# A change to a kernel

A Trainium2 kernel in raw Bass. Each change is traced through the code before it is run; then its result is given, and at the end why.

## The inputs

The reference program's inputs, by name, type and shape:

~~~text
r_bottom_output: float32 [2048, 128]
ids: int32 [2048, 26]
tbl_0: float32 [1000, 128]
tbl_1: float32 [1250, 128]
tbl_2: float32 [1250, 128]
tbl_3: float32 [1250, 128]
tbl_4: float32 [1250, 128]
tbl_5: float32 [1000, 128]
tbl_6: float32 [1250, 128]
tbl_7: float32 [1000, 128]
tbl_8: float32 [1250, 128]
tbl_9: float32 [125000, 128]
tbl_10: float32 [12500, 128]
tbl_11: float32 [1000, 128]
tbl_12: float32 [1250, 128]
tbl_13: float32 [1000, 128]
tbl_14: float32 [1000, 128]
tbl_15: float32 [1000, 128]
tbl_16: float32 [12500, 128]
tbl_17: float32 [1250, 128]
tbl_18: float32 [1000, 128]
tbl_19: float32 [12500, 128]
tbl_20: float32 [1250, 128]
tbl_21: float32 [12500, 128]
tbl_22: float32 [1250, 128]
tbl_23: float32 [1000, 128]
tbl_24: float32 [12500, 128]
tbl_25: float32 [1000, 128]
W_top1: float32 [479, 512]
b_top1: float32 [512]
W_top2: float32 [512, 256]
b_top2: float32 [256]
W_top3: float32 [256, 1]
~~~

## The kernel

This version passes the check below.

~~~python
from contextlib import ExitStack
import numpy as np
import concourse.bass as bass
from concourse import mybir
F32 = mybir.dt.float32
F16 = mybir.dt.float16
BF16 = mybir.dt.bfloat16
I32 = mybir.dt.int32
ALU = mybir.AluOpType
ACT = mybir.ActivationFunctionType
P = 128
BATCH = 2048
D = 128
NTAB = 26
NF = NTAB + 1
FP = 32
TILES = BATCH // P
TB = 2
BLOCKS = TILES // TB
NB = TB * P
S = 4
Q = P // S
QB = TB * Q
UQ = 16
UNITS = Q // UQ
K = (NF - 1) // 2
FC = 9
PC = FC * K
NC = NF // FC
GW = NF + K
H1, H2 = 512, 256
V = 1000
VP = 125
VC = V // VP
SPLIT = 3
PICKABLE = [0, 5, 7, 11, 13, 14, 15]
TABLE_AT = [f for f in range(NTAB) if f not in PICKABLE] + PICKABLE
X = len(PICKABLE)
X0 = NF - X
FIRST_PICK = [X0 + 1, X0]
ORDER = [0] + [f + 1 for f in TABLE_AT]
def cut(start, sizes, end):
    out = []
    for n in sizes:
        out.append(range(start, start + n))
        start += n
    assert start == end
    return out
ROWS = [cut(0, [4, 4, 4, 4, 4, 1], FIRST_PICK[0]), cut(0, [4, 4, 4, 4, 3, 1], FIRST_PICK[1])]
PICKS = [cut(FIRST_PICK[0], [2, 2, 2], NF), cut(FIRST_PICK[1], [3, 2, 2], NF)]
NR, NP = 6, 3
CUT_ORDER = list(range(1, X)) + [0]
STEPS = [("pick", 0, 0), ("gram", 1, 0), ("rows", 0, 0), ("gram", 1, 1), ("rows", 0, 1), ("pick", 0, 1),
         ("rows", 0, 2), ("pick", 0, 2), ("rows", 0, 3), ("pick", 1, 0), ("rows", 0, 4), ("rows", 0, 5),
         ("pick", 1, 1), ("gram", 0, 0), ("rows", 1, 0), ("gram", 0, 1), ("rows", 1, 1), ("dense", 1),
         ("rows", 1, 2), ("pick", 1, 2), ("rows", 1, 3), ("dense", 2), ("rows", 1, 4), ("rows", 1, 5), ("dense", 3)]
LAST_STEPS = [("pick", 0, 0), ("gram", 1, 0), ("rows", 0, 0), ("gram", 1, 1), ("rows", 0, 1), ("pick", 0, 1),
              ("rows", 0, 2), ("pick", 0, 2), ("rows", 0, 3), ("pick", 1, 0), ("rows", 0, 4), ("rows", 0, 5),
              ("pick", 1, 1), ("gram", 0, 0), ("gram", 0, 1), ("rows", 1, 0), ("rows", 1, 1), ("dense", 1),
              ("bottom", 0), ("rows", 1, 2), ("pick", 1, 2), ("dense", 2), ("rows", 1, 3), ("dense", 3),
              ("dense", 1, 0), ("rows", 1, 4), ("dense", 2, 0), ("dense", 3, 0), ("rows", 1, 5)]
GROUP_AT = {step: n for n, step in enumerate(s for s in STEPS if s[0] in ("pick", "rows"))}
GROUPS = len(GROUP_AT)
RING = 3
assert GROUPS % RING == 0
assert list(GROUP_AT) == [s for s in LAST_STEPS if s[0] in ("pick", "rows")]
ROWS_END = [GROUP_AT["rows", t, NR - 1] + 1 for t in range(TB)]
PICKS_END = [max(GROUP_AT["pick", t, g] for g in range(NP)) + 1 for t in range(TB)]
TILE_START = [min(n for s, n in GROUP_AT.items() if s[1] == t) for t in range(TB)]
TILE_END = [max(n for s, n in GROUP_AT.items() if s[1] == t) + 1 for t in range(TB)]
MLP = 7
RUNS = BLOCKS + 1
SP_SAMPLES, POOL_SAMPLES = range(0, 3), range(3, S)
def pair_rows():
    rows = []
    for f in range(NF):
        for k in range(1, K + 1):
            a, b = sorted((ORDER[f], ORDER[(f + k) % NF]))
            rows.append(a * NF - a * (a + 1) // 2 + b - a - 1)
    return rows
def wait(eng, sem, value):
    if isinstance(value, int) and value <= 0:
        return
    eng.wait_ge(sem, value)
def tower(nc, bottom, idx_rows, idx_cols, tables, w1p, w1b, b1, w2, b2, w3, consts, out):
    with ExitStack() as ctx:
        def sb(name, shape, dt=F32):
            return ctx.enter_context(nc.sbuf_tensor(name, shape, dt))
        def sem(name):
            return ctx.enter_context(nc.semaphore(name))
        const = sb("const", [P, P + VC])
        ident = const[:, 0:P]
        w1p_sb = sb("w1p_sb", [PC, NC, H1])
        w1b_sb = sb("w1b_sb", [P, H1])
        w2_sb = sb("w2_sb", [P, H1 // P, H2])
        w3_sb = sb("w3_sb", [P, H2 // P])
        b1_sb = sb("b1_sb", [P, H1 // P])
        b2_sb = sb("b2_sb", [P, H2 // P])
        parts = sb("parts", [VP, X, SPLIT, VC, D], BF16)
        raw = [sb(f"raw{n}", [VP, VC, D]) for n in range(2)]
        idx = [sb(f"idx{t}", [P, FIRST_PICK[0] - 1], I32) for t in range(TB)]
        rows = [sb(f"rows{t}", [P, FIRST_PICK[t], D]) for t in range(TB)]
        ids32 = [sb(f"ids32_{t}", [P, X * P], I32) for t in range(TB)]
        ids16 = [sb(f"ids16_{t}", [P, X * P], F16) for t in range(TB)]
        onehot = [sb(f"onehot{t}", [VP, VC, X * P], BF16) for t in range(TB)]
        feat = [sb(f"feat{t}", [P, Q, S, FP]) for t in range(TB)]
        gram = sb("gram", [P, NF, QB])
        gram_last = gram[:, :, :].rearrange("p g q -> p (g q)").rearrange("p (t g q) -> p t g q", t=TB, g=NF)
        pairs = sb("pairs", [PC, NC, S, QB])
        pairs_last = pairs[:, :, :, :].rearrange("p c s q -> p (c s q)")\
            .rearrange("p (t c s q) -> p t c s q", t=TB, c=NC, s=S)
        botT = sb("botT", [P, S, TB, Q])
        h1 = sb("h1", [P, H1 // P, NB])
        h2 = sb("h2", [P, H2 // P, NB])
        y = sb("y", [1, BLOCKS, NB])
        scratch = nc.dram_tensor("scratch", (BLOCKS - 1, P, GW, QB), F32, kind="Internal").ap()
        scratch_last = nc.dram_tensor("scratch_last", (TB, P, GW, Q), F32, kind="Internal").ap()
        turn_ps = ctx.enter_context(nc.psum_tensor("turn_ps", [P, RING, 4, P], F32))
        gram_ps = ctx.enter_context(nc.psum_tensor("gram_ps", [P, 2, 512], F32))
        mlp_ps = ctx.enter_context(nc.psum_tensor("mlp_ps", [P, 2, 2, NB], F32))
        const_in = sem("const_in")
        weights_in = sem("weights_in")
        raw_in = [sem(f"raw_in{n}") for n in range(2)]
        split = sem("split")
        part_lo = sem("part_lo")
        pad_zero = sem("pad_zero")
        idx_in = [sem(f"idx_in{t}") for t in range(TB)]
        bottom_in = [sem(f"bottom_in{t}") for t in range(TB)]
        ids_in = [sem(f"ids_in{t}") for t in range(TB)]
        gathered = [[sem(f"gathered{t}_{k}") for k in range(NR)] for t in range(TB)]
        tile_open = sem("tile_open")
        group_done = sem("group_done")
        group_out = sem("group_out")
        ids_fp16 = sem("ids_fp16")
        onehot_done = sem("onehot_done")
        unit_done = sem("unit_done")
        unit_out = sem("unit_out")
        gram_stored = sem("gram_stored")
        pairs_in = [sem(f"pairs_in{c}") for c in range(NC)]
        pairs_in_pool = [sem(f"pairs_in_pool{c}") for c in range(NC)]
        bot_done = sem("bot_done")
        mlp_done = sem("mlp_done")
        mlp_out = sem("mlp_out")
        y_stored = sem("y_stored")
        block = ctx.enter_context(nc.Block())
        def pair_rows_of(scratch_of, c, s):
            flat = scratch_of[s * FP:(s + 1) * FP, :, :].rearrange("f g q -> (f g) q")
            at = FC * c * (GW + 1) + 1
            return flat[at:at + FC * (GW + 1), :].rearrange("(f g) n -> f g n", g=GW + 1)[:, 0:K, :]
        @block.sync
        def _(sp):
            def load_ids(b, t):
                T = TB * b + t
                wait(sp, ids_fp16, T - 1)
                sp.dma_start(ids32[t][:, :], idx_cols[T].to_broadcast((P, X * P))).then_inc(ids_in[t], 16)
            def load_tile(b, t):
                T = TB * b + t
                wait(sp, group_done, GROUPS * (b - 1) + ROWS_END[t])
                sp.dma_start(idx[t][:, :], idx_rows[T]).then_inc(idx_in[t], 16)
                sp.dma_start(rows[t][:, 0, :], bottom[T]).then_inc(bottom_in[t], 16)
            def store_gram(units, gram_of, scratch_of):
                sp.wait_ge(unit_out, units)
                sp.dma_start(scratch_of[:, 0:NF, :], gram_of).then_inc(gram_stored, 16)
                sp.dma_start(scratch_of[:, NF:GW, :], gram_of[:, 0:K, :]).then_inc(gram_stored, 16)
            def load_pairs(run, pairs_of, scratch_of, samples=range(S)):
                sp.wait_ge(gram_stored, 2 * 16 * (run + 1))
                sp.wait_ge(bot_done, min(run, BLOCKS - 1) + 1 if isinstance(run, int) else run + 1)
                for c in range(NC):
                    for s in samples:
                        sp.dma_start(pairs_of(c, s), pair_rows_of(scratch_of, c, s)).then_inc(pairs_in[c], 16)
            def store_block(b):
                store_gram(TB * UNITS * (b + 1), gram[:, :, :], scratch[b])
            def load_block(b):
                load_pairs(b, lambda c, s: pairs[:, c, s, :], scratch[b])
            def store_y(blocks, samples, runs):
                sp.wait_ge(mlp_out, MLP * runs)
                sp.dma_start(out[:, blocks, samples], y[:, blocks, samples]).then_inc(y_stored, 16)
            def load_raw(n):
                wait(sp, part_lo, n - 1)
                sp.dma_start(raw[n % 2][:, :, :], tables[PICKABLE[CUT_ORDER[n]]].rearrange("(c p) d -> p c d", p=VP))\
                    .then_inc(raw_in[n % 2], 16)
            load_tile(0, 0)
            load_ids(0, 0)
            sp.dma_start(const[:, :], consts).then_inc(const_in, 16)
            load_raw(0)
            load_raw(1)
            load_tile(0, 1)
            load_ids(0, 1)
            for n in range(2, X):
                load_raw(n)
            for dst, src in ((w1p_sb, w1p), (w1b_sb, w1b), (w2_sb, w2), (w3_sb, w3), (b1_sb, b1), (b2_sb, b2)):
                sp.dma_start(dst[:], src).then_inc(weights_in, 16)
            load_ids(1, 0)
            load_tile(1, 0)
            with sp.Fori(1, BLOCKS - 1) as i:
                load_ids(i, 1)
                load_tile(i, 1)
                store_block(i - 1)
                load_ids(i + 1, 0)
                load_block(i - 1)
                load_tile(i + 1, 0)
            load_ids(BLOCKS - 1, 1)
            load_tile(BLOCKS - 1, 1)
            store_block(BLOCKS - 2)
            load_block(BLOCKS - 2)
            for t in range(TB):
                store_gram(TB * UNITS * (BLOCKS - 1) + UNITS * (t + 1), gram_last[:, t, :, :], scratch_last[t])
                load_pairs(BLOCKS - 1 + t, lambda c, s: pairs_last[:, t, c, s, :], scratch_last[t],
                           range(S) if t == 0 else SP_SAMPLES)
            store_y(slice(0, BLOCKS - 1), slice(0, NB), BLOCKS - 1)
            store_y(slice(BLOCKS - 1, BLOCKS), slice(0, P), BLOCKS)
            store_y(slice(BLOCKS - 1, BLOCKS), slice(P, NB), RUNS)
            sp.wait_ge(y_stored, 16 * 3)
        @block.gpsimd
        def _(pool):
            def gather_tile(b, t):
                pool.wait_ge(idx_in[t], 16 * (b + 1))
                wait(pool, group_done, GROUPS * (b - 1) + ROWS_END[t])
                pool.sem_inc(tile_open, 1)
                for k, group in enumerate(ROWS[t]):
                    for j in group:
                        if j == 0:
                            continue
                        pool.indirect_dma_start(
                            rows[t][:, j, :], None, tables[TABLE_AT[j - 1]],
                            bass.IndirectOffsetOnAxis(ap=idx[t][:, j - 1:j], axis=0)).then_inc(gathered[t][k], 16)
            for t in range(TB):
                gather_tile(0, t)
            with pool.Fori(1, BLOCKS) as i:
                for t in range(TB):
                    gather_tile(i, t)
            pool.wait_ge(gram_stored, 2 * 16 * RUNS)
            pool.wait_ge(bot_done, BLOCKS)
            for c in range(NC):
                for s in POOL_SAMPLES:
                    pool.dma_start(pairs_last[:, TB - 1, c, s, :], pair_rows_of(scratch_last[TB - 1], c, s))\
                        .then_inc(pairs_in_pool[c], 16)
        @block.tensor
        def _(pe):
            def group_slot(b, n):
                wait(pe, group_out, GROUPS * b + n - RING + 1)
            def turn_rows(b, t, k):
                n = GROUP_AT["rows", t, k]
                group_slot(b, n)
                if k == 0:
                    pe.wait_ge(bottom_in[t], 16 * (b + 1))
                loads = len([j for j in ROWS[t][k] if j])
                pe.wait_ge(gathered[t][k], 16 * loads * (b + 1))
                for a, j in enumerate(ROWS[t][k]):
                    last = pe.transpose(turn_ps[:, n % RING, a, :], rows[t][:, j, :], ident)
                last.then_inc(group_done, 1)
            def pick_rows(b, t, g):
                n = GROUP_AT["pick", t, g]
                group_slot(b, n)
                pe.wait_ge(onehot_done, TB * b + t + 1)
                for a, j in enumerate(PICKS[t][g]):
                    x = j - X0
                    if isinstance(b, int) and b == 0:
                        pe.wait_ge(part_lo, CUT_ORDER.index(x) + 1)
                    for c in range(VC):
                        for m in range(SPLIT):
                            last = pe.matmul(turn_ps[:, n % RING, a, :], parts[:, x, m, c, :],
                                             onehot[t][:, c, x * P:(x + 1) * P],
                                             start=(c == 0 and m == 0), stop=(c == VC - 1 and m == SPLIT - 1))
                last.then_inc(group_done, 1)
            def gram_unit(b, t, u):
                T = TB * b + t
                if u == 0:
                    pe.wait_ge(group_out, GROUPS * b + TILE_END[t])
                wait(pe, unit_out, UNITS * T + u - 1)
                for r in range(UQ):
                    for s in range(S):
                        last = pe.matmul(gram_ps[s * FP:(s + 1) * FP, u % 2, r * NF:(r + 1) * NF],
                                         feat[t][:, u * UQ + r, s, :], feat[t][:, u * UQ + r, s, 0:NF],
                                         start=(r == 0), stop=True, skip_group_check=True)
                last.then_inc(unit_done, 1)
            def dense(run, layer, t=None):
                n = NB if t is None else P
                if layer == 1:
                    pe.wait_ge(bot_done, run + 1)
                    if t is not None:
                        pe.wait_ge(mlp_out, MLP * run)
                    if isinstance(run, int) and run == 0:
                        pe.wait_ge(weights_in, 16 * 6)
                    bot = botT[:, :, :, :].rearrange("d s t q -> d (s t q)") if t is None else botT[:, :, t, :]
                    for j in range(4):
                        pe.matmul(mlp_ps[:, j // 2, j % 2, 0:n], w1b_sb[:, j * P:(j + 1) * P], bot,
                                  start=(j % 2 == 0), stop=False, skip_group_check=True)
                    for c in range(NC):
                        samples = len(SP_SAMPLES) if t == TB - 1 else S
                        pe.wait_ge(pairs_in[c], 16 * S * run + 16 * samples)
                        if t == TB - 1:
                            pe.wait_ge(pairs_in_pool[c], 16 * len(POOL_SAMPLES))
                        chunk = pairs[:, c, :, :] if t is None else pairs_last[:, t, c, :, :]
                        for j in range(4):
                            last = pe.matmul(mlp_ps[:, j // 2, j % 2, 0:n], w1p_sb[:, c, j * P:(j + 1) * P],
                                             chunk.rearrange("p s q -> p (s q)"),
                                             start=False, stop=(c == NC - 1), skip_group_check=True)
                            if c == NC - 1:
                                last.then_inc(mlp_done, 1)
                elif layer == 2:
                    for j in range(2):
                        for c in range(4):
                            if j == 0:
                                pe.wait_ge(mlp_out, MLP * run + max(2, c + 1))
                            last = pe.matmul(mlp_ps[:, j, 0, 0:n], w2_sb[:, c, j * P:(j + 1) * P], h1[:, c, 0:n],
                                             start=(c == 0), stop=(c == 3))
                        last.then_inc(mlp_done, 1)
                else:
                    for c in range(2):
                        pe.wait_ge(mlp_out, MLP * run + 5 + c)
                        last = pe.matmul(mlp_ps[0:1, 0, 0, 0:n], w3_sb[:, c:c + 1], h2[:, c, 0:n],
                                         start=(c == 0), stop=(c == 1))
                    last.then_inc(mlp_done, 1)
            def first_block():
                for kind, *step in STEPS:
                    if kind == "pick":
                        pick_rows(0, *step)
                    elif kind == "rows":
                        turn_rows(0, *step)
                    elif kind == "gram" and step[0] == 0:
                        gram_unit(0, *step)
            def block_steps(b, steps):
                for kind, *step in steps:
                    if kind == "pick":
                        pick_rows(b, *step)
                    elif kind == "rows":
                        turn_rows(b, *step)
                    elif kind == "gram":
                        gram_unit(b - step[0], *step)
                    elif kind == "dense" and len(step) == 1:
                        dense(b - 1, *step)
                    elif kind == "dense":
                        dense(b, *step)
            pe.wait_ge(const_in, 16)
            pe.wait_ge(pad_zero, TB)
            first_block()
            with pe.Fori(1, BLOCKS - 1) as i:
                block_steps(i, STEPS)
            block_steps(BLOCKS - 1, LAST_STEPS)
            for u in range(UNITS):
                gram_unit(BLOCKS - 1, 1, u)
            for layer in (1, 2, 3):
                dense(RUNS - 1, layer, 1)
        @block.scalar
        def _(act):
            def group_copy(b, kind, t, k):
                n = GROUP_AT[kind, t, k]
                group = ROWS[t][k] if kind == "rows" else PICKS[t][k]
                act.wait_ge(group_done, GROUPS * b + n + 1)
                if n == TILE_START[t]:
                    wait(act, unit_done, UNITS * (TB * (b - 1) + t + 1))
                    wait(act, bot_done, b)
                act.activation(feat[t][:, :, :, group.start:group.stop].rearrange("d q s f -> d f s q"),
                               turn_ps[:, n % RING, 0:len(group), :].rearrange("d f (s q) -> d f s q", s=S),
                               ACT.Copy).then_inc(group_out, 1)
            def bottom_copy(run, groups, tiles):
                act.wait_ge(group_out, groups)
                for t in tiles:
                    last = act.activation(botT[:, :, t, :], feat[t][:, :, :, 0].rearrange("d q s -> d s q"), ACT.Copy)
                last.then_inc(bot_done, 1)
            def dense_copy(run, layer, t=None):
                n = NB if t is None else P
                for j in {1: range(4), 2: range(4, 6), 3: range(6, 7)}[layer]:
                    act.wait_ge(mlp_done, MLP * run + (j // 2 * 2 + 2 if layer == 1 else j + 1))
                    if layer == 1:
                        last = act.activation(h1[:, j, 0:n], mlp_ps[:, j // 2, j % 2, 0:n], ACT.Relu,
                                              bias=b1_sb[:, j:j + 1])
                    elif layer == 2:
                        last = act.activation(h2[:, j - 4, 0:n], mlp_ps[:, j - 4, 0, 0:n], ACT.Relu,
                                              bias=b2_sb[:, j - 4:j - 3])
                    elif t is None:
                        last = act.activation(y[0:1, run, :].rearrange("p (t s q) -> p s t q", s=S, t=TB),
                                              mlp_ps[0:1, 0, 0, :].rearrange("p (s t q) -> p s t q", s=S, t=TB),
                                              ACT.Copy)
                    else:
                        last = act.activation(y[0:1, BLOCKS - 1, t * P:(t + 1) * P], mlp_ps[0:1, 0, 0, 0:P], ACT.Copy)
                    last.then_inc(mlp_out, 1)
            def first_block():
                for kind, *step in STEPS:
                    if kind in ("pick", "rows"):
                        group_copy(0, kind, *step)
                bottom_copy(0, GROUPS, range(TB))
            def block_steps(b, steps):
                for kind, *step in steps:
                    if kind in ("pick", "rows"):
                        group_copy(b, kind, *step)
                    elif kind == "dense" and len(step) == 1:
                        dense_copy(b - 1, *step)
                    elif kind == "dense":
                        dense_copy(b, *step)
                    elif kind == "bottom":
                        bottom_copy(b, GROUPS * b + TILE_END[0], (0,))
            first_block()
            act.wait_ge(weights_in, 16 * 6)
            with act.Fori(1, BLOCKS - 1) as i:
                block_steps(i, STEPS)
                bottom_copy(i, GROUPS * (i + 1), range(TB))
            block_steps(BLOCKS - 1, LAST_STEPS)
            bottom_copy(RUNS - 1, GROUPS * BLOCKS, (1,))
            for layer in (1, 2, 3):
                dense_copy(RUNS - 1, layer, 1)
        @block.vector
        def _(dve):
            def onehots(b, t):
                dve.wait_ge(ids_in[t], 16 * (b + 1))
                dve.tensor_copy(ids16[t][:, :], ids32[t][:, :]).then_inc(ids_fp16, 1)
                dve.wait_ge(ids_fp16, TB * b + t + 1)
                wait(dve, group_done, GROUPS * (b - 1) + PICKS_END[t])
                cols = slice((FIRST_PICK[t] - X0) * P, X * P)
                for c in range(VC):
                    last = dve.tensor_scalar(onehot[t][:, c, cols], ids16[t][0:VP, cols], const[0:VP, P + c:P + c + 1],
                                             None, ALU.is_equal)
                last.then_inc(onehot_done, 1)
            def gram_copy(T, t, gram_of):
                if t == 0:
                    wait(dve, gram_stored, 16 * T)
                for u in range(UNITS):
                    dve.wait_ge(unit_done, UNITS * T + u + 1)
                    dve.tensor_copy(gram_of[:, :, u * UQ:(u + 1) * UQ].rearrange("p g q -> p q g"),
                                    gram_ps[:, u % 2, 0:UQ * NF].rearrange("p (q g) -> p q g", g=NF))\
                       .then_inc(unit_out, 1)
            for t in range(TB):
                dve.memset(feat[t][:, :, :, NF:FP], 0.0).then_inc(pad_zero, 1)
            dve.wait_ge(const_in, 16)
            onehots(0, 0)
            for n, x in enumerate(CUT_ORDER):
                whole = raw[n % 2]
                dve.wait_ge(raw_in[n % 2], 16 * (n // 2 + 1))
                dve.tensor_copy(parts[:, x, 0, :, :], whole[:, :, :]).then_inc(split, 1)
                dve.wait_ge(split, 3 * n + 1)
                dve.tensor_tensor(whole[:, :, :], whole[:, :, :], parts[:, x, 0, :, :], ALU.subtract)\
                   .then_inc(split, 1)
                dve.wait_ge(split, 3 * n + 2)
                dve.tensor_copy(parts[:, x, 1, :, :], whole[:, :, :]).then_inc(split, 1)
                dve.wait_ge(split, 3 * n + 3)
                dve.tensor_tensor(parts[:, x, 2, :, :], whole[:, :, :], parts[:, x, 1, :, :], ALU.subtract)\
                   .then_inc(part_lo, 1)
            onehots(0, 1)
            gram_copy(0, 0, gram[:, :, 0:Q])
            with dve.Fori(1, BLOCKS - 1) as i:
                onehots(i, 0)
                gram_copy(2 * i - 1, 1, gram[:, :, Q:QB])
                onehots(i, 1)
                gram_copy(2 * i, 0, gram[:, :, 0:Q])
            onehots(BLOCKS - 1, 0)
            gram_copy(TILES - 3, 1, gram[:, :, Q:QB])
            onehots(BLOCKS - 1, 1)
            for t in range(TB):
                gram_copy(TILES - TB + t, t, gram_last[:, t, :, :])
def kernel(**inputs):
    import concourse.bacc as bacc
    from concourse.bass_utils import run_bass_kernel_spmd
    nc = bacc.Bacc("TRN2", target_bir_lowering=False, num_devices=1)
    arrays = {}
    def given(name, a):
        a = np.ascontiguousarray(a)
        arrays[name] = a
        return nc.dram_tensor(name, a.shape, mybir.dt.from_np(a.dtype), kind="ExternalInput").ap()
    ids = np.asarray(inputs["ids"])
    w1 = np.asarray(inputs["W_top1"])
    npairs = NF * K
    bottom = given("bottom", np.asarray(inputs["r_bottom_output"]).reshape(TILES, P, D))
    idx_rows = given("idx_rows", ids[:, TABLE_AT[:FIRST_PICK[0] - 1]].reshape(TILES, P, FIRST_PICK[0] - 1))
    idx_cols = given("idx_cols", ids[:, PICKABLE].reshape(TILES, P, X).transpose(0, 2, 1).reshape(TILES, 1, X * P))
    tables = [given(f"tbl_{f}", inputs[f"tbl_{f}"]) for f in range(NTAB)]
    w1p = given("w1p", w1[pair_rows()].reshape(NC, PC, H1).transpose(1, 0, 2))
    w1b = given("w1b", w1[npairs:])
    b1 = given("b1", np.asarray(inputs["b_top1"]).reshape(H1 // P, P).T)
    w2 = given("w2", np.asarray(inputs["W_top2"]).reshape(H1 // P, P, H2).transpose(1, 0, 2))
    b2 = given("b2", np.asarray(inputs["b_top2"]).reshape(H2 // P, P).T)
    w3 = given("w3", np.asarray(inputs["W_top3"]).reshape(H2 // P, P).T)
    consts = np.zeros((P, P + VC), np.float32)
    consts[:, 0:P] = np.eye(P)
    consts[:, P:] = np.arange(P)[:, None] + VP * np.arange(VC)[None, :]
    consts = given("consts", consts)
    out = nc.dram_tensor("out", (1, BLOCKS, NB), F32, kind="ExternalOutput").ap()
    tower(nc, bottom, idx_rows, idx_cols, tables, w1p, w1b, b1, w2, b2, w3, consts, out)
    r = run_bass_kernel_spmd(nc, [arrays], core_ids=[0])
    return r.results[0]["out"].reshape(BATCH, 1)
~~~

## The check

Each version is built for the chip and then run in the instruction-level simulator with its race detector on. The run must end, and the outputs must be finite and agree with the reference within bounds. A version can fail by a data race, a semaphore race, a deadlock, NaN or inf, wrong values, a read of memory that it has not written, or a refusal by the build. The simulator fills memory that was never written with NaN and refuses most reads of bytes that still belong to an earlier tile.

## Change 1, to the kernel above

~~~diff
--- before.py
+++ after.py
@@ -4,7 +4,7 @@
 from concourse import mybir
 F32 = mybir.dt.float32
 F16 = mybir.dt.float16
-BF16 = mybir.dt.bfloat16
+F32R = mybir.dt.float32r
 I32 = mybir.dt.int32
 ALU = mybir.AluOpType
 ACT = mybir.ActivationFunctionType
@@ -32,12 +32,11 @@
 V = 1000
 VP = 125
 VC = V // VP
-SPLIT = 3
-PICKABLE = [0, 5, 7, 11, 13, 14, 15]
-TABLE_AT = [f for f in range(NTAB) if f not in PICKABLE] + PICKABLE
-X = len(PICKABLE)
-X0 = NF - X
-FIRST_PICK = [X0 + 1, X0]
+SPLIT = 2
+PICKED = [0, 5, 7, 11, 13, 14, 15]
+X = len(PICKED)
+TABLE_AT = [f for f in range(NTAB) if f not in PICKED] + PICKED
+R = NF - X
 ORDER = [0] + [f + 1 for f in TABLE_AT]
 def cut(start, sizes, end):
     out = []
@@ -46,28 +45,22 @@
         start += n
     assert start == end
     return out
-ROWS = [cut(0, [4, 4, 4, 4, 4, 1], FIRST_PICK[0]), cut(0, [4, 4, 4, 4, 3, 1], FIRST_PICK[1])]
-PICKS = [cut(FIRST_PICK[0], [2, 2, 2], NF), cut(FIRST_PICK[1], [3, 2, 2], NF)]
-NR, NP = 6, 3
-CUT_ORDER = list(range(1, X)) + [0]
-STEPS = [("pick", 0, 0), ("gram", 1, 0), ("rows", 0, 0), ("gram", 1, 1), ("rows", 0, 1), ("pick", 0, 1),
-         ("rows", 0, 2), ("pick", 0, 2), ("rows", 0, 3), ("pick", 1, 0), ("rows", 0, 4), ("rows", 0, 5),
-         ("pick", 1, 1), ("gram", 0, 0), ("rows", 1, 0), ("gram", 0, 1), ("rows", 1, 1), ("dense", 1),
-         ("rows", 1, 2), ("pick", 1, 2), ("rows", 1, 3), ("dense", 2), ("rows", 1, 4), ("rows", 1, 5), ("dense", 3)]
-LAST_STEPS = [("pick", 0, 0), ("gram", 1, 0), ("rows", 0, 0), ("gram", 1, 1), ("rows", 0, 1), ("pick", 0, 1),
-              ("rows", 0, 2), ("pick", 0, 2), ("rows", 0, 3), ("pick", 1, 0), ("rows", 0, 4), ("rows", 0, 5),
-              ("pick", 1, 1), ("gram", 0, 0), ("gram", 0, 1), ("rows", 1, 0), ("rows", 1, 1), ("dense", 1),
-              ("bottom", 0), ("rows", 1, 2), ("pick", 1, 2), ("dense", 2), ("rows", 1, 3), ("dense", 3),
-              ("dense", 1, 0), ("rows", 1, 4), ("dense", 2, 0), ("dense", 3, 0), ("rows", 1, 5)]
+ROWS = cut(0, [4, 4, 4, 4, 3, 1], R)
+PICKS = cut(R, [2, 2, 2, 1], NF)
+NR, NP = len(ROWS), len(PICKS)
+HOT = 2
+assert NP % HOT == 0
+STEPS = [("gram", 1, 0), ("rows", 0, 0), ("gram", 1, 1), ("pick", 0), ("rows", 0, 1), ("pick", 1),
+         ("rows", 0, 2), ("pick", 2), ("rows", 0, 3), ("pick", 3), ("rows", 0, 4), ("rows", 0, 5),
+         ("dense", 1), ("gram", 0, 0), ("rows", 1, 0), ("gram", 0, 1), ("rows", 1, 1),
+         ("rows", 1, 2), ("dense", 2), ("rows", 1, 3), ("rows", 1, 4), ("rows", 1, 5), ("dense", 3)]
 GROUP_AT = {step: n for n, step in enumerate(s for s in STEPS if s[0] in ("pick", "rows"))}
 GROUPS = len(GROUP_AT)
-RING = 3
+RING = 4
 assert GROUPS % RING == 0
-assert list(GROUP_AT) == [s for s in LAST_STEPS if s[0] in ("pick", "rows")]
+FEAT_START = [min(GROUP_AT["rows", t, 0], GROUP_AT["pick", 0]) for t in range(TB)]
+FEAT_END = [max(GROUP_AT["rows", t, NR - 1], GROUP_AT["pick", NP - 1]) + 1 for t in range(TB)]
 ROWS_END = [GROUP_AT["rows", t, NR - 1] + 1 for t in range(TB)]
-PICKS_END = [max(GROUP_AT["pick", t, g] for g in range(NP)) + 1 for t in range(TB)]
-TILE_START = [min(n for s, n in GROUP_AT.items() if s[1] == t) for t in range(TB)]
-TILE_END = [max(n for s, n in GROUP_AT.items() if s[1] == t) + 1 for t in range(TB)]
 MLP = 7
 RUNS = BLOCKS + 1
 SP_SAMPLES, POOL_SAMPLES = range(0, 3), range(3, S)
@@ -96,14 +89,14 @@
         w3_sb = sb("w3_sb", [P, H2 // P])
         b1_sb = sb("b1_sb", [P, H1 // P])
         b2_sb = sb("b2_sb", [P, H2 // P])
-        parts = sb("parts", [VP, X, SPLIT, VC, D], BF16)
+        parts = sb("parts", [VP, X, SPLIT, VC, D], F32R)
         raw = [sb(f"raw{n}", [VP, VC, D]) for n in range(2)]
-        idx = [sb(f"idx{t}", [P, FIRST_PICK[0] - 1], I32) for t in range(TB)]
-        rows = [sb(f"rows{t}", [P, FIRST_PICK[t], D]) for t in range(TB)]
-        ids32 = [sb(f"ids32_{t}", [P, X * P], I32) for t in range(TB)]
-        ids16 = [sb(f"ids16_{t}", [P, X * P], F16) for t in range(TB)]
-        onehot = [sb(f"onehot{t}", [VP, VC, X * P], BF16) for t in range(TB)]
+        idx = [sb(f"idx{t}", [P, R - 1], I32) for t in range(TB)]
+        rows = [sb(f"rows{t}", [P, R, D]) for t in range(TB)]
         feat = [sb(f"feat{t}", [P, Q, S, FP]) for t in range(TB)]
+        ids32 = sb("ids32", [P, X * NB], I32)
+        ids16 = sb("ids16", [P, X * NB], F16)
+        onehot = [sb(f"onehot{h}", [VP, VC, 2 * NB], F32R) for h in range(HOT)]
         gram = sb("gram", [P, NF, QB])
         gram_last = gram[:, :, :].rearrange("p g q -> p (g q)").rearrange("p (t g q) -> p t g q", t=TB, g=NF)
         pairs = sb("pairs", [PC, NC, S, QB])
@@ -126,7 +119,7 @@
         pad_zero = sem("pad_zero")
         idx_in = [sem(f"idx_in{t}") for t in range(TB)]
         bottom_in = [sem(f"bottom_in{t}") for t in range(TB)]
-        ids_in = [sem(f"ids_in{t}") for t in range(TB)]
+        ids_in = sem("ids_in")
         gathered = [[sem(f"gathered{t}_{k}") for k in range(NR)] for t in range(TB)]
         tile_open = sem("tile_open")
         group_done = sem("group_done")
@@ -149,10 +142,9 @@
             return flat[at:at + FC * (GW + 1), :].rearrange("(f g) n -> f g n", g=GW + 1)[:, 0:K, :]
         @block.sync
         def _(sp):
-            def load_ids(b, t):
-                T = TB * b + t
-                wait(sp, ids_fp16, T - 1)
-                sp.dma_start(ids32[t][:, :], idx_cols[T].to_broadcast((P, X * P))).then_inc(ids_in[t], 16)
+            def load_ids(b):
+                wait(sp, ids_fp16, b)
+                sp.dma_start(ids32[:, :], idx_cols[b].to_broadcast((P, X * NB))).then_inc(ids_in, 16)
             def load_tile(b, t):
                 T = TB * b + t
                 wait(sp, group_done, GROUPS * (b - 1) + ROWS_END[t])
@@ -177,29 +169,26 @@
                 sp.dma_start(out[:, blocks, samples], y[:, blocks, samples]).then_inc(y_stored, 16)
             def load_raw(n):
                 wait(sp, part_lo, n - 1)
-                sp.dma_start(raw[n % 2][:, :, :], tables[PICKABLE[CUT_ORDER[n]]].rearrange("(c p) d -> p c d", p=VP))\
+                sp.dma_start(raw[n % 2][:, :, :], tables[PICKED[n]].rearrange("(c p) d -> p c d", p=VP))\
                     .then_inc(raw_in[n % 2], 16)
             load_tile(0, 0)
-            load_ids(0, 0)
+            load_ids(0)
             sp.dma_start(const[:, :], consts).then_inc(const_in, 16)
             load_raw(0)
             load_raw(1)
             load_tile(0, 1)
-            load_ids(0, 1)
             for n in range(2, X):
                 load_raw(n)
             for dst, src in ((w1p_sb, w1p), (w1b_sb, w1b), (w2_sb, w2), (w3_sb, w3), (b1_sb, b1), (b2_sb, b2)):
                 sp.dma_start(dst[:], src).then_inc(weights_in, 16)
-            load_ids(1, 0)
+            load_ids(1)
             load_tile(1, 0)
             with sp.Fori(1, BLOCKS - 1) as i:
-                load_ids(i, 1)
                 load_tile(i, 1)
                 store_block(i - 1)
-                load_ids(i + 1, 0)
+                load_ids(i + 1)
                 load_block(i - 1)
                 load_tile(i + 1, 0)
-            load_ids(BLOCKS - 1, 1)
             load_tile(BLOCKS - 1, 1)
             store_block(BLOCKS - 2)
             load_block(BLOCKS - 2)
@@ -217,7 +206,7 @@
                 pool.wait_ge(idx_in[t], 16 * (b + 1))
                 wait(pool, group_done, GROUPS * (b - 1) + ROWS_END[t])
                 pool.sem_inc(tile_open, 1)
-                for k, group in enumerate(ROWS[t]):
+                for k, group in enumerate(ROWS):
                     for j in group:
                         if j == 0:
                             continue
@@ -244,29 +233,29 @@
                 group_slot(b, n)
                 if k == 0:
                     pe.wait_ge(bottom_in[t], 16 * (b + 1))
-                loads = len([j for j in ROWS[t][k] if j])
+                loads = len([j for j in ROWS[k] if j])
                 pe.wait_ge(gathered[t][k], 16 * loads * (b + 1))
-                for a, j in enumerate(ROWS[t][k]):
+                for a, j in enumerate(ROWS[k]):
                     last = pe.transpose(turn_ps[:, n % RING, a, :], rows[t][:, j, :], ident)
                 last.then_inc(group_done, 1)
-            def pick_rows(b, t, g):
-                n = GROUP_AT["pick", t, g]
+            def pick_rows(b, g):
+                n = GROUP_AT["pick", g]
                 group_slot(b, n)
-                pe.wait_ge(onehot_done, TB * b + t + 1)
-                for a, j in enumerate(PICKS[t][g]):
-                    x = j - X0
+                pe.wait_ge(onehot_done, NP * b + g + 1)
+                for a, j in enumerate(PICKS[g]):
+                    x = j - R
                     if isinstance(b, int) and b == 0:
-                        pe.wait_ge(part_lo, CUT_ORDER.index(x) + 1)
+                        pe.wait_ge(part_lo, x + 1)
                     for c in range(VC):
                         for m in range(SPLIT):
-                            last = pe.matmul(turn_ps[:, n % RING, a, :], parts[:, x, m, c, :],
-                                             onehot[t][:, c, x * P:(x + 1) * P],
+                            last = pe.matmul(turn_ps[:, n % RING, 2 * a:2 * a + 2, :], parts[:, x, m, c, :],
+                                             onehot[g % HOT][:, c, a * NB:(a + 1) * NB],
                                              start=(c == 0 and m == 0), stop=(c == VC - 1 and m == SPLIT - 1))
                 last.then_inc(group_done, 1)
             def gram_unit(b, t, u):
                 T = TB * b + t
                 if u == 0:
-                    pe.wait_ge(group_out, GROUPS * b + TILE_END[t])
+                    pe.wait_ge(group_out, GROUPS * b + FEAT_END[t])
                 wait(pe, unit_out, UNITS * T + u - 1)
                 for r in range(UQ):
                     for s in range(S):
@@ -328,32 +317,46 @@
                         turn_rows(b, *step)
                     elif kind == "gram":
                         gram_unit(b - step[0], *step)
-                    elif kind == "dense" and len(step) == 1:
+                    elif kind == "dense":
                         dense(b - 1, *step)
-                    elif kind == "dense":
-                        dense(b, *step)
             pe.wait_ge(const_in, 16)
             pe.wait_ge(pad_zero, TB)
             first_block()
             with pe.Fori(1, BLOCKS - 1) as i:
                 block_steps(i, STEPS)
-            block_steps(BLOCKS - 1, LAST_STEPS)
+            block_steps(BLOCKS - 1, STEPS)
             for u in range(UNITS):
                 gram_unit(BLOCKS - 1, 1, u)
-            for layer in (1, 2, 3):
-                dense(RUNS - 1, layer, 1)
+            for t in range(TB):
+                for layer in (1, 2, 3):
+                    dense(BLOCKS - 1 + t, layer, t)
         @block.scalar
         def _(act):
-            def group_copy(b, kind, t, k):
-                n = GROUP_AT[kind, t, k]
-                group = ROWS[t][k] if kind == "rows" else PICKS[t][k]
-                act.wait_ge(group_done, GROUPS * b + n + 1)
-                if n == TILE_START[t]:
+            def feat_free(b, n, t):
+                if n == FEAT_START[t]:
                     wait(act, unit_done, UNITS * (TB * (b - 1) + t + 1))
                     wait(act, bot_done, b)
+            def rows_copy(b, t, k):
+                n, group = GROUP_AT["rows", t, k], ROWS[k]
+                act.wait_ge(group_done, GROUPS * b + n + 1)
+                feat_free(b, n, t)
                 act.activation(feat[t][:, :, :, group.start:group.stop].rearrange("d q s f -> d f s q"),
                                turn_ps[:, n % RING, 0:len(group), :].rearrange("d f (s q) -> d f s q", s=S),
                                ACT.Copy).then_inc(group_out, 1)
+            def picks_copy(b, g):
+                n, group = GROUP_AT["pick", g], PICKS[g]
+                bank = turn_ps[:, n % RING, 0:TB * len(group), :].rearrange("d (f t) n -> d t f n", t=TB)
+                act.wait_ge(group_done, GROUPS * b + n + 1)
+                for t in range(TB):
+                    feat_free(b, n, t)
+                    last = act.activation(feat[t][:, :, :, group.start:group.stop].rearrange("d q s f -> d f s q"),
+                                          bank[:, t, :, :].rearrange("d f (s q) -> d f s q", s=S), ACT.Copy)
+                last.then_inc(group_out, 1)
+            def copy_group(b, kind, step):
+                if kind == "rows":
+                    rows_copy(b, *step)
+                elif kind == "pick":
+                    picks_copy(b, *step)
             def bottom_copy(run, groups, tiles):
                 act.wait_ge(group_out, groups)
                 for t in tiles:
@@ -378,39 +381,42 @@
                     last.then_inc(mlp_out, 1)
             def first_block():
                 for kind, *step in STEPS:
-                    if kind in ("pick", "rows"):
-                        group_copy(0, kind, *step)
+                    copy_group(0, kind, step)
                 bottom_copy(0, GROUPS, range(TB))
             def block_steps(b, steps):
                 for kind, *step in steps:
-                    if kind in ("pick", "rows"):
-                        group_copy(b, kind, *step)
-                    elif kind == "dense" and len(step) == 1:
+                    copy_group(b, kind, step)
+                    if kind == "dense":
                         dense_copy(b - 1, *step)
-                    elif kind == "dense":
-                        dense_copy(b, *step)
-                    elif kind == "bottom":
-                        bottom_copy(b, GROUPS * b + TILE_END[0], (0,))
             first_block()
             act.wait_ge(weights_in, 16 * 6)
             with act.Fori(1, BLOCKS - 1) as i:
                 block_steps(i, STEPS)
                 bottom_copy(i, GROUPS * (i + 1), range(TB))
-            block_steps(BLOCKS - 1, LAST_STEPS)
-            bottom_copy(RUNS - 1, GROUPS * BLOCKS, (1,))
-            for layer in (1, 2, 3):
-                dense_copy(RUNS - 1, layer, 1)
+            block_steps(BLOCKS - 1, STEPS)
+            for t in range(TB):
+                bottom_copy(BLOCKS - 1 + t, GROUPS * BLOCKS, (t,))
+            for t in range(TB):
+                for layer in (1, 2, 3):
+                    dense_copy(BLOCKS - 1 + t, layer, t)
         @block.vector
         def _(dve):
-            def onehots(b, t):
-                dve.wait_ge(ids_in[t], 16 * (b + 1))
-                dve.tensor_copy(ids16[t][:, :], ids32[t][:, :]).then_inc(ids_fp16, 1)
-                dve.wait_ge(ids_fp16, TB * b + t + 1)
-                wait(dve, group_done, GROUPS * (b - 1) + PICKS_END[t])
-                cols = slice((FIRST_PICK[t] - X0) * P, X * P)
+            def ids_convert(b):
+                dve.wait_ge(ids_in, 16 * (b + 1))
+                wait(dve, onehot_done, NP * b)
+                dve.tensor_copy(ids16[:, :], ids32[:, :]).then_inc(ids_fp16, 1)
+            def onehots(b, g):
+                group = PICKS[g]
+                if g == 0:
+                    dve.wait_ge(ids_fp16, b + 1)
+                if g < HOT:
+                    wait(dve, group_done, GROUPS * (b - 1) + GROUP_AT["pick", g + NP - HOT] + 1)
+                else:
+                    dve.wait_ge(group_done, GROUPS * b + GROUP_AT["pick", g - HOT] + 1)
                 for c in range(VC):
-                    last = dve.tensor_scalar(onehot[t][:, c, cols], ids16[t][0:VP, cols], const[0:VP, P + c:P + c + 1],
-                                             None, ALU.is_equal)
+                    last = dve.tensor_scalar(onehot[g % HOT][:, c, 0:len(group) * NB],
+                                             ids16[0:VP, (group.start - R) * NB:(group.stop - R) * NB],
+                                             const[0:VP, P + c:P + c + 1], None, ALU.is_equal)
                 last.then_inc(onehot_done, 1)
             def gram_copy(T, t, gram_of):
                 if t == 0:
@@ -423,29 +429,33 @@
             for t in range(TB):
                 dve.memset(feat[t][:, :, :, NF:FP], 0.0).then_inc(pad_zero, 1)
             dve.wait_ge(const_in, 16)
-            onehots(0, 0)
-            for n, x in enumerate(CUT_ORDER):
+            def cut_table(n):
                 whole = raw[n % 2]
                 dve.wait_ge(raw_in[n % 2], 16 * (n // 2 + 1))
-                dve.tensor_copy(parts[:, x, 0, :, :], whole[:, :, :]).then_inc(split, 1)
-                dve.wait_ge(split, 3 * n + 1)
-                dve.tensor_tensor(whole[:, :, :], whole[:, :, :], parts[:, x, 0, :, :], ALU.subtract)\
-                   .then_inc(split, 1)
-                dve.wait_ge(split, 3 * n + 2)
-                dve.tensor_copy(parts[:, x, 1, :, :], whole[:, :, :]).then_inc(split, 1)
-                dve.wait_ge(split, 3 * n + 3)
-                dve.tensor_tensor(parts[:, x, 2, :, :], whole[:, :, :], parts[:, x, 1, :, :], ALU.subtract)\
+                dve.tensor_copy(parts[:, n, 0, :, :], whole[:, :, :]).then_inc(split, 1)
+                dve.wait_ge(split, n + 1)
+                dve.tensor_tensor(parts[:, n, 1, :, :], whole[:, :, :], parts[:, n, 0, :, :], ALU.subtract)\
                    .then_inc(part_lo, 1)
-            onehots(0, 1)
+            ids_convert(0)
+            for g in range(NP):
+                onehots(0, g)
+                for j in PICKS[g]:
+                    cut_table(j - R)
             gram_copy(0, 0, gram[:, :, 0:Q])
             with dve.Fori(1, BLOCKS - 1) as i:
-                onehots(i, 0)
+                ids_convert(i)
+                for g in range(HOT):
+                    onehots(i, g)
                 gram_copy(2 * i - 1, 1, gram[:, :, Q:QB])
-                onehots(i, 1)
+                for g in range(HOT, NP):
+                    onehots(i, g)
                 gram_copy(2 * i, 0, gram[:, :, 0:Q])
-            onehots(BLOCKS - 1, 0)
+            ids_convert(BLOCKS - 1)
+            for g in range(HOT):
+                onehots(BLOCKS - 1, g)
             gram_copy(TILES - 3, 1, gram[:, :, Q:QB])
-            onehots(BLOCKS - 1, 1)
+            for g in range(HOT, NP):
+                onehots(BLOCKS - 1, g)
             for t in range(TB):
                 gram_copy(TILES - TB + t, t, gram_last[:, t, :, :])
 def kernel(**inputs):
@@ -461,8 +471,8 @@
     w1 = np.asarray(inputs["W_top1"])
     npairs = NF * K
     bottom = given("bottom", np.asarray(inputs["r_bottom_output"]).reshape(TILES, P, D))
-    idx_rows = given("idx_rows", ids[:, TABLE_AT[:FIRST_PICK[0] - 1]].reshape(TILES, P, FIRST_PICK[0] - 1))
-    idx_cols = given("idx_cols", ids[:, PICKABLE].reshape(TILES, P, X).transpose(0, 2, 1).reshape(TILES, 1, X * P))
+    idx_rows = given("idx_rows", ids[:, TABLE_AT[:R - 1]].reshape(TILES, P, R - 1))
+    idx_cols = given("idx_cols", ids[:, PICKED].reshape(BLOCKS, NB, X).transpose(0, 2, 1).reshape(BLOCKS, 1, X * NB))
     tables = [given(f"tbl_{f}", inputs[f"tbl_{f}"]) for f in range(NTAB)]
     w1p = given("w1p", w1[pair_rows()].reshape(NC, PC, H1).transpose(1, 0, 2))
     w1b = given("w1b", w1[npairs:])
~~~

### Trace

1. The diff, hunk by hunk.
- Constants: `BF16` goes and `F32R` comes; `SPLIT` 3→2; `PICKABLE`→`PICKED`; R=20 rows per tile for both tiles; picks are per block, `PICKS` = [2,2,2,1]; `HOT`=2; new `STEPS`, no `LAST_STEPS`; `RING` 3→4; `FEAT_START`/`FEAT_END`.
- SBUF: `parts` F32R, `rows` 20 each, one `ids32`/`ids16` of 7·256 columns, `onehot` [125,8,512] F32R ×2.
- Semaphores: `ids_in` becomes one; `ids_fp16` counts blocks; `onehot_done` counts 4 per block.
- Sync: `load_ids(b)` per block; `load_raw` in natural order.
- Pool: `ROWS[t]`→`ROWS`.
- Tensor: `pick_rows(b, g)` writes 256 columns; the tail runs both last dense runs after the grams.
- Scalar: `picks_copy` does two activations per group; the tail has two `bottom_copy` calls.
- Vector: `ids_convert`, `onehots(b, g)`, `cut_table`.
- Host: `idx_cols` is (8, 1, 1792).

2. SBUF bytes per partition: const 544, w1p 6144, w1b 2048, w2 4096, w3+b1+b2 32, parts 7·2·8·128·4=57344, raw 8192, idx 152, rows 20480, feat 32768, ids32 7168, ids16 3584, onehot 32768, gram 6912, pairs 3072, botT 1024, h1 4096, h2 2048, y 8192. The sum is 200664 against about 212992 usable, so it fits with some 12 KiB left. PSUM: turn_ps 4·2048=8192, gram_ps 4096, mlp_ps 4096; exactly 16384, eight banks. Each ring slot is one whole bank.

3. Group numbers from `STEPS`: rows(0,0)=0, pick0=1, rows(0,1)=2, pick1=3, rows(0,2)=4, pick2=5, rows(0,3)=6, pick3=7, rows(0,4)=8, rows(0,5)=9, rows(1,0..5)=10..15. GROUPS=16, 16%4=0. `ROWS_END`=[10,16], `FEAT_START`=[0,1], `FEAT_END`=[10,16]. `cut(0, [4,4,4,4,3,1], R)` ends at 20 and `cut(R, [2,2,2,1], NF)` at 27; both assertions hold.

4. Are the new operands legal? The matmul has both inputs F32R, K=125, M=128, and N=256 into fp32 PSUM. The output view `2 * a:2 * a + 2, :` is [128,2,128] against a moving [125,256]; the element counts agree, and two features fill 512 columns of one bank. Writers of F32R are `tensor_copy`, `tensor_tensor` and `tensor_scalar`, each with F32R as its output dtype, so the values are produced in that dtype before the PE reads them. The Trainium skill does not give the mantissa width of float32r. The second part stores `whole` minus the rounded first part, so whatever the first part drops goes into the residual; selection multiplies by 1.0 or 0.0. Only the residual's own rounding is left. A small numerical and builder risk stays open.

5. Does the second feature's `start` destroy the first? The skill page on PSUM says `first_mm` clears bits over the bank, not data. Feature a=0 has run all 16 matmuls before a=1 starts, so it never accumulates again. Closed.

6. Index layout. `reshape(BLOCKS, NB, X).transpose(0, 2, 1)` gives feature-major, 256 samples each, tile 0 first. `onehots` reads `ids16` columns from (group.start-20)·256 and writes `onehot` from column 0; `pick_rows` reads a·256. `"d (f t) n -> d t f n"` takes slot 2a+t to tile t. Feature 20+x is `TABLE_AT[19+x]`=`PICKED[x]`, matching `cut_table(j - R)` and `load_raw(n)`. For g=3 one feature is written and read (256 columns); the stale half of `onehot[1]` is never read.

7. ids pipeline. `load_ids(b)` waits `ids_fp16` ≥ b, which conversion b-1 raises after reading `ids32`. `ids_convert(b)` waits `ids_in` ≥ 16(b+1), so one load at a time owns that semaphore. It also waits `onehot_done` ≥ 4b before overwriting `ids16`, and `onehots(b, 0)` waits `ids_fp16` ≥ b+1 for the read. These waits cover the Vector engine's own hazards, which the skill warns are not covered by program order.

8. onehot reuse. For g=0, b=3 the wait is `group_done` ≥ 32+5+1=38: pick2 of block 2, the last reader of `onehot[0]`. For g=1: 40, pick3. For g=2, b=3: 48+2=50, pick0 of the same block; g=3: 52. With b=0 the first two are negative and skipped. PE waits `onehot_done` ≥ 4b+g+1. Closed.

9. First block for deadlock. DVE: onehot 0, cut 0, cut 1, onehot 1, cut 2, cut 3, then onehot 2 waiting `group_done` ≥ 2. PE needs rows(0,0), `onehot_done` 1 and `part_lo` 1 then 2; all are available. SP: `load_raw(6)` waits `part_lo` ≥ 5, reached by cut 4 after onehot 2. Tile (0,0)'s idx, bottom and const were issued earlier. onehot 3 waits for 4, pick1, needing `part_lo` 4. No cycle. In `cut_table`, `split` ≥ n+1 orders the copy before the subtract; `part_lo` n-1 means table n-2 is finished with its raw buffer.

10. Middle trip i=3. DVE: convert, onehots 0 and 1, gram_copy(5), onehots 2 and 3, gram_copy(6). PE: gram(1,0) of T=5 waits `group_out` ≥ 48, rows(0,0), gram(1,1) waits `unit_out` ≥ 10 (T=4 copied in trip 2), pick0, and so on. onehot 2 waits 50, pick0, after both gram units in PE order, so DVE's gram_copy(5) does not block it. `dense` 1 of run 2 now precedes gram(0,0): it needs `pairs_in` ≥ 192, loaded by SP's `load_block(2)` after `store_block(2)` waiting `unit_out` ≥ 12, i.e. gram_copy(5). SP's `load_ids(4)` between them waits `ids_fp16` ≥ 4, raised by convert(3) at the trip's head. gram_copy(6) waits `gram_stored` ≥ 96, the same stores. No cycle.

11. feat reuse by picks. Does pick0's copy overwrite feat[1] while gram T=5 reads it? `feat_free(b, n, t)` at n=1, t=1 waits `unit_done` ≥ 2·(4+2)=12, all units through T=5, and `bot_done` ≥ 3. PE issues gram(1,1) before pick0, so the wait can be met. For t=0, n=0 waits 10, T=4. The gram of tile 0 waits `group_out` ≥ 16b+10, after pick3 (8) and rows(0,5). `picks_copy` increments once on its last activation; ScalarE is strict FIFO by the skill's account, and the first activation of the pair precedes it.

12. PSUM ring. `group_slot` waits `group_out` ≥ 16b+n-3: the copy of group n-4, same bank, finished. The single increment per pick group keeps the count at 16 per block.

13. Tail. Block 7 runs `STEPS` with dense run 6. ACT then raises `bot_done` to 8 and 9. SP: `store_gram` for t=0 waits `unit_out` ≥ 30, `load_pairs(7)` waits `bot_done` ≥ 8; ACT reaches that without SP, since all loads for run 6 are earlier. Overwriting pairs is safe as run 6's layer copies precede `bot_done` 8. PE's gram of T=15 comes before `dense(7, 1, 0)`, so `unit_out` 32 arrives. `dense(7,1,0)` waits `mlp_out` ≥ 49 and `pairs_in` ≥ 512; `dense(8,1,1)` waits 56, 560 and 16 from Pool. botT for t=1 is written while run 7 reads only t=0. `store_y` thresholds 49, 56, 63 match 7 per run.

14. Row side. rows hold j 0..19, idx 19 columns, `TABLE_AT[:R - 1]` 19 tables; loads per k are 3,4,4,4,3,1, and both Pool and PE use the same `ROWS`. No removed name remains in use in the printed code.

15. Weighing: no race, cycle or layout error was found. The riskiest new access is picks writing feat[1] ten groups early, closed by `feat_free` with `FEAT_START[1]`=1. The remaining uncertainty is float32r handling by builder and simulator. The forecast is a pass.

Verdict before the run: it passes the check (chance of passing: 83 in 100).

### Result

The version failed with a semaphore race.

~~~text
SemaphoreRace: SP (I-253) increments semaphore 132:pairs_in0 from 512 to 528 and is not ordered after PE (I-2054)'s wait for it >= 512, which can be met by SP (I-236) (incremented it to 464), SP (I-237) (incremented it to 480), SP (I-238) (incremented it to 496), SP (I-239) (incremented it to 512) and also by SP (I-237) (incremented it to 480), SP (I-238) (incremented it to 496), SP (I-239) (incremented it to 512) and this update: on hardware the wait may pass after either.
~~~

## Trying a fix

`dense(7, 1, 0)` on PE waits for `pairs_in0` >= 16·4·7 + 16·4 = 512. Run 7's four loads, I-236 to I-239, bring 464 to 512; I-253 is run 8's first load and brings 528. Its completion could replace I-236's in that count. Run 8's loads wait for `bot_done` >= 9, but change 1's tail loop `bottom_copy(BLOCKS - 1 + t, ...)` raises 8 and 9 together, before any `dense_copy` of run 7. Nothing then holds I-253 behind PE's wait. The kernel before ran run 7's copies first. A repair must raise 9 only after run 7's layer-1 copies, whose `mlp_done` waits follow PE's waits on all `pairs_in[c]`. Merging the two tail loops on ACT does so, keeps the new schedule and leaves SP's thresholds alone.

~~~diff
--- before.py
+++ after.py
@@ -397,5 +397,4 @@
             for t in range(TB):
                 bottom_copy(BLOCKS - 1 + t, GROUPS * BLOCKS, (t,))
-            for t in range(TB):
                 for layer in (1, 2, 3):
                     dense_copy(BLOCKS - 1 + t, layer, t)
~~~

`bot_done` 9 now follows run 7's `mlp_done` waits, so SP's run 8 loads come after PE's waits for 512 in all three chunks. No cycle appears: run 7 needs only `bot_done` 8 and loads that SP issues before waiting for 9, and PE needs 9 only in `dense(8, 1, 1)`. Earlier blocks already raise `bot_done` after the previous run's copies. What remains is a fault hidden behind this one, such as float32r accuracy. Chance of passing: 90 in 100.

The patched version failed with a semaphore race.

~~~text
SemaphoreRace: SP (I-253) increments semaphore 132:pairs_in0 from 512 to 528 and is not ordered after PE (I-2054)'s wait for it >= 512, which can be met by SP (I-236) (incremented it to 464), SP (I-237) (incremented it to 480), SP (I-238) (incremented it to 496), SP (I-239) (incremented it to 512) and also by SP (I-237) (incremented it to 480), SP (I-238) (incremented it to 496), SP (I-239) (incremented it to 512) and this update: on hardware the wait may pass after either.
~~~

### A second try, on top of the first

The unchanged message shows that the first cause was wrong about SP's threshold, so its patch fell short. `load_pairs(8)` asks `min(run, BLOCKS - 1) + 1`, min(8, 7) + 1 = 8, not 9: I-253, run 8's first load (512 to 528), never waits for `bot_done` 9. Its other bound, `unit_out` >= 32 in `store_gram`, ordered it before change 1 because `LAST_STEPS` put `("dense", 1, 0)` ahead of tile 15's grams on PE. Change 1 issues those grams before `dense(7, 1, 0)` and its wait for 512, so `unit_out` 32 no longer proves that wait has passed. The repair must make run 8 ask for 9, which the merged ACT loop raises only after run 7's copies. `run + 1` does that and leaves every earlier run's value as it was.

~~~diff
--- before.py
+++ after.py
@@ -157,5 +157,5 @@
             def load_pairs(run, pairs_of, scratch_of, samples=range(S)):
                 sp.wait_ge(gram_stored, 2 * 16 * (run + 1))
-                sp.wait_ge(bot_done, min(run, BLOCKS - 1) + 1 if isinstance(run, int) else run + 1)
+                sp.wait_ge(bot_done, run + 1)
                 for c in range(NC):
                     for s in samples:
~~~

I-253 now waits for `bot_done` 9, which follows run 7's `mlp_done` waits and so PE's waits for 512 on all three `pairs_in[c]`. No cycle: ACT reaches 9 once run 7 is finished, and run 7 uses loads SP issued earlier, with `bot_done` 8. Pool's loads use their own semaphores and a disjoint half of `pairs`, so their wait for 8 can stay. A hidden fault or float32r accuracy remains the risk. Chance of passing: 90 in 100.

The patched version passed the check.

The run confirms both hunks together, in the simulator; no chip was run. The patch cures the race but adds more order than needed: run 8's SP loads need only follow the PE's layer 1 waits of run 7, or the loads that those waits count, yet `bot_done` 9 now follows all three of its layers. Neither "must" in the tries holds: by the code, waits of SP for 512 on each `pairs_in[c]` before run 8's loads would also order them; no run tested that. By the code `run + 1` alone would not suffice, because the unmerged loop raises 8 and 9 together; no run tested it alone.

## Why change 1 failed

The Trainium skill's DMA page says that two DMAs in flight on one semaphore can meet a count before the earlier has landed. A later load on it is safe when ordered after the wait, or after the loads that the wait counts. The kernel before had the first order, through the PE's program order and SP's wait for `unit_out` 32.

The trace in hindsight. Step 13 went wrong. It says "`dense(7,1,0)` waits `mlp_out` ≥ 49 and `pairs_in` ≥ 512; `dense(8,1,1)` waits 56, 560 and 16 from Pool", and checks that each total is reachable, never that only run 7's increments can make 512. It noted that the PE's gram of T=15 comes first, "so `unit_out` 32 arrives", and used this only against deadlock.

It also gave the `bot_done` threshold of `load_pairs(7)` and none for run 8, although it saw ACT raise 8 and 9. Evaluating SP's wait for run 8, then asking which of its waits implies the PE's, would have shown none. `gram_stored` counts stores and does not imply the PE's wait. Step 7 asked that question of `ids_in` and answered it soundly.

Step 15's "ten groups early" is a miscount: picks start at group 1 and tile 1's rows at 10, nine apart.

To carry over. When a change moves a wait on a cumulative DMA semaphore, the loads that raise it, or anything that ordered the two, check for each wait that the increments it does not count are ordered after that wait, or after the increments it counts; a reachable total is not enough.
